# A change to a kernel

A Trainium2 kernel in raw Bass. Each change is traced through the code before it is run; then its result is given, and at the end why.

## The inputs

From the reference program:

~~~python
kernel_name = 'mk_seq_postln_d1_jaxref_r4_fa05a4'
~~~

The reference program's inputs, by name, type and shape:

~~~text
L0_attn_x: float32 [8, 1024, 256]
L0_attn_Wq: float32 [256, 256]
L0_attn_bq: float32 [256]
L0_attn_Wk: float32 [256, 256]
L0_attn_bk: float32 [256]
L0_attn_Wv: float32 [256, 256]
L0_attn_bv: float32 [256]
L0_attn_Wo: float32 [256, 256]
L0_attn_bo: float32 [256]
L0_ffn_router_w0: float32 [256, 32]
L0_ffn_wg0: float32 [32, 256, 128]
L0_ffn_wu0: float32 [32, 256, 128]
L0_ffn_wd0: float32 [32, 128, 256]
L0_ffn_router_w1: float32 [256, 32]
L0_ffn_wg1: float32 [32, 256, 128]
L0_ffn_wu1: float32 [32, 256, 128]
L0_ffn_wd1: float32 [32, 128, 256]
~~~

## The kernel

This version passes the check below. Parts that the changes do not touch are left out, as marked.

~~~python
import numpy as np
import math
import concourse.bass as bass
from concourse import mybir
from contextlib import ExitStack
F32, BF16, I32, U32 = mybir.dt.float32, mybir.dt.bfloat16, mybir.dt.int32, mybir.dt.uint32
F32R = mybir.dt.float32r
ALU, ACT, AX = mybir.AluOpType, mybir.ActivationFunctionType, mybir.AxisListType
P = 128
L, D, H, DH = 1024, 256, 16, 16
DC = D // P
G = 4
HALF = 512
KC = L // P
UPB = H // G
STEPS = (L // HALF) * KC
SPB = UPB * STEPS
# ... lines 18 to 32 left out
EPS = 1e-5
NE, HID, NG, TOPK = 32, 128, 2, 2
RSQRT_SEED = 0x5F3759DF
def n_tiles(tokens):
# ... lines 37 to 42 stand in the diff
    at, out = 0, {}
    for name, width in (("ident", P), ("iota", max(n_tiles(nb * L), nb * NE)), ("scan", KC), ("pid", 1), ("spots", TOPK)):
        out[name] = (at, width)
        at += width
# ... lines 47 to 55 left out
def schedule(nb):
    b_jobs, a_jobs = {}, {}
    put = lambda jobs, t, *job: jobs.setdefault(t, []).append(job)
# ... lines 59 to 62 left out
        for c, at in enumerate((start - 56, start - 24)):
# ... lines 64 to 70 left out
        at = chain_at(nb, b)
# ... lines 72 to 82 left out
        at = dict(O=22, norm=23, scale=38, T=48, L=50, x1=48, top2=55, exp=67, route=68, choose=69, marks=72, R=75, ranks=76,
                  rank_sums=77, choices=81)
        rate = 1
    else:
        at = dict(O=22, norm=23, scale=38, T=40, L=41, x1=40, top2=43, exp=45, route=46, choose=46, marks=47, R=48, ranks=49,
                  rank_sums=50, choices=52, table=53, E=55)
# ... lines 89 to 97 left out
ROW = D + 1
NSET = 5
SPILL = 3 * P
LISTS = NG * TOPK
QUARTERS = 4
QUARTER = L // QUARTERS
HEADS, LONE_HEADS = (0, 2, 1, 3), (0, 1, 2, 3)
MAX_STEPS, NORM_STEPS, TOP_STEPS, ROUTE_STEPS, RANK_STEPS = 2, 2 * KC + 13, 2 * KC * NG + 2, 8, 11
# ... lines 106 to 117 stand in the diff
    return nb * L - 2 * P
def region(nb):
    return P + home(nb)
# ... lines 121 to 124 left out
def program(nc, nb, dram, cols, width):
    b_jobs, a_jobs = schedule(nb)
    n_steps = SPB * nb
    first = min(b_jobs)
    steps_end = n_steps + PV_LAG
    n_units = UPB * nb
    n_blank = NG * NE // BLANK
    heads_of = lambda t: HEADS if t + LEAD < n_steps else LONE_HEADS
# ... lines 133 to 138 left out
    for t in range(first, steps_end):
        if 0 <= t < n_steps:
            for j in heads_of(t):
                b_no[("S", t, j)] = nb_all
# ... lines 143 to 146 left out
        if 0 <= t + LEAD < n_steps:
# ... lines 148 to 152 left out
        if t + LEAD == n_steps - 1:
            b_lone, a_lone = nb_all, na_all
    with ExitStack() as ctx:
        ps = lambda name, shape: ctx.enter_context(nc.psum_tensor(name, shape, F32))
        sem = lambda name: ctx.enter_context(nc.semaphore(name))
        class Region:
            def __init__(self, at, end):
                self.at, self.end = at, end
            def tensor(self, name, shape, dt=F32):
                t = nc.alloc_sbuf_tensor_at(name + "_sb", shape, dt, offset=self.at)
                self.at += -(-math.prod(shape[1:]) * (2 if dt == BF16 else 4) // 32) * 32
                assert self.at <= self.end, (name, self.at, self.end)
                return t
        kept = Region(SBUF_FROM, SBUF_TO)
        sb = kept.tensor
        keep = {
            "rank": sb("rank", [P, TOPK, NG, 2 * KC]),
            "expert": sb("expert", [P, TOPK, NG, 2 * KC]),
            "listed": sb("listed", [P, TOPK, NG, 2 * KC], I32),
            "weight": sb("weight", [P, TOPK, NG, nb * KC]),
            "spill": sb("spill", [P, NG, NE]),
            "counts": sb("counts", [P, nb + 1, NG, NE]),
            "consts": sb("consts", [P, width]),
            "place": sb("place", [P, TOPK, nb * KC], I32),
        }
        early_row = sb("early_row", [2, P], I32)
        WGU, WD, WE = NE * DC * 2 * HID, D, NE // WCHUNK
# ... lines 180 to 182 left out
        w0 = Region(w0_at, w1_at)
        sb = w0.tensor
        x_t = sb("x_t", [P, DC, L])
        w_q, w_k, w_v = (sb(n, [P, DC, D]) for n in ("w_q", "w_k", "w_v"))
# ... lines 187 to 193 left out
        w_o = sb("w_o", [P, DC, D])
# ... lines 195 to 199 left out
        w1 = Region(w1_at, t_at)
        sb = w1.tensor
        q_stack[1], k_stack[1] = sb("q_stack1", [P, PAIRS_U, L]), sb("k_stack1", [P, PAIRS_U, L])
        o_feat_at = w1.at
        o_feat[1] = sb("o_feat1", [P, DC, L])
        o_den = sb("o_den", [P, DC, L])
        y = sb("y", [P, KC, D])
        v_sb[1] = sb("v_sb1", [P, KC * H * VW + DH])
        logits = sb("logits", [P, KC * NG, NE])
        shifted = sb("shifted", [P, KC * NG * NE + KC * NG])
        top_val = sb("top_val", [P, KC * NG, 8])
        top_idx = sb("top_idx", [P, KC * NG, 8], U32)
        hot = [sb(f"hot{i}", [P, NG, KC, NE], BF16) for i in range(TOPK)]
        totals_at = w1.at
        totals, incl = (sb(n, [P, NG * NE * KC]) for n in ("totals", "incl"))
        den = sb("den", [P, H * L // P])
        denom = sb("denom", [P, KC * NG])
        stats, mean_var = sb("stats", [P, KC, 6]), sb("mean_var", [P, KC, 2])
        rstd, half_var, newton, shift = (sb(n, [P, KC]) for n in ("rstd", "half_var", "newton", "shift"))
        spilling = sb("spilling", [P, NG])
        tri_bf, ones_bf = (sb(n, [P, P], BF16) for n in ("tri_bf", "ones_bf"))
# ... lines 221 to 225 left out
        attn = Region(t_at, SBUF_TO)
        sb = attn.tensor
        x_rows = [sb(f"x_rows{i}", [P, ROW]) for i in range(2)]
        tiles_at = attn.at
        probs = [sb(f"probs{i}", [P, G, HALF]) for i in range(NPR)]
        o_raw = sb("o_raw", [P, 2, HALF])
        stage = [sb(f"stage{i}", [P, TOPK, ROW]) for i in range(2)]
        bo_row = sb("bo_row", [P, D])
        blank_row = sb("blank", [P, ROW])
        bias = sb("bias", [P, 3, DC])
        listed = keep["listed"]
# ... lines 237 to 240 left out
        x1_of = lambda b: x1_cols(parts[0][:, :, :].rearrange("p n l -> p (n l)") if b < nb - 2 else v_sb[b % 2][:, 0:KC * D])
        first_k_swapped = y[:, 0:L // D, :].rearrange("p t d -> p (t d)")
        swapped_of = lambda b, c, which: first_k_swapped if (b, c, which) == (0, 0, 1) else swapped_tile[:, :]
        ps_a = [ps(f"ps_a{i}", [P, 2, HALF]) for i in range(NAR)]
        ps_b = [ps(f"ps_b{i}", [P, HALF]) for i in range(NBR)]
        ps_o = ps("ps_o", [P, HALF])
# ... lines 247 to 268 left out
        s_pool, s_mask = sem("pool_step"), sem("upper_parts_made")
# ... lines 270 to 278 left out
        s_list = [sem(f"rows_listed{i}") for i in range(2)]
        s_table, s_owner = sem("table_step"), sem("owners_made")
        consts = keep["consts"]
# ... lines 282 to 285 left out
        pool_no = {}
        k_step = lambda b, c: SPB * b + (-48, -16)[c]
        pool_order = []
        for b in range(nb):
            for c in range(DC):
                pool_order.append((k_step(b, c), "split", (b, c)))
            pool_order.append((SPB * b + (57 if b < nb - 1 else SPB), "bias_y", (b,)))
            if b < nb - 1:
                pool_order.append((SPB * (b + 1) + 8, "norm_o", (b,)))
                pool_order.append((chain_at(nb, b)["choose"], "choose", (b,)))
# ... lines 296 to 305 left out
        listed_before = lambda b, t: 16 * (LISTS * (b * KC // 2 + (t // 2 if b < nb - 2 else 0)) + (TOPK * (t // 2) if b == nb - 2 else 0))
# ... lines 307 to 313 left out
        def rotate(eng, b, c, which):
# ... lines 315 to 319 left out
            eng.tensor_tensor(f[:, :], f[:, :], trig[:, 0, :], ALU.mult).then_inc(s_pool, 1)
            eng.tensor_tensor(swapped, swapped, trig[:, 1, :], ALU.mult).then_inc(s_pool, 1)
            eng.wait_ge(s_pool, at + 2)
            eng.tensor_tensor(f[:, :], f[:, :], swapped, ALU.add).then_inc(s_pool, 1)
        def lower(eng, b, c, which):
# ... lines 325 to 330 left out
            eng.tensor_tensor(parts[which][:, 1, :], feat[which][:, :], parts[which][:, 0, :],
                              ALU.subtract).then_inc(s_pool, 1)
        def upper(vec, b, c, which):
            n = b * DC + c
            vec.wait_ge(s_pool, pool_no[("split", (b, c))] + 3 * (which + 1))
# ... lines 336 to 343 left out
        def norm_o(eng, b):
# ... lines 345 to 347 left out
            for c in range(DC):
                o = o_feat[b % 2][:, c, :]
                eng.tensor_tensor(o, o, o_den[:, c, :], ALU.mult).then_inc(s_pool, 1)
                eng.wait_ge(s_pool, at + 2 * c + 1)
                eng.tensor_scalar(o, o, bias[:, 2, c:c + 1], None, ALU.add).then_inc(s_pool, 1)
        def choose(pool, b):
# ... lines 354 to 361 left out
            pool.tensor_scalar(keep["weight"][:, 0, :, tile], by(denom[:, :]), 0.5, None, ALU.mult).then_inc(s_route, 1)
            for kk in range(TOPK):
                pool.tensor_copy(keep["expert"][:, kk, :, half], by(top_idx[:, :, kk])).then_inc(s_route, 1)
            pool.wait_ge(s_route, at + 5)
            pool.tensor_tensor(keep["weight"][:, 1, :, tile], by(exps[:, n * NE:]),
                               keep["weight"][:, 0, :, tile], ALU.mult).then_inc(s_route, 1)
        def rank_sums(pool, b):
# ... lines 369 to 375 left out
            pool.tensor_tensor(get(totals[:, :]), get(totals[:, :]),
                              keep["counts"][:, b, :, :].unsqueeze(3).to_broadcast([P, NG, NE, KC]), ALU.add).then_inc(s_rank, 1)
            pool.wait_ge(s_rank, at + 4)
            pool.tensor_tensor(keep["counts"][:, b + 1, :, :], keep["counts"][:, b, :, :],
                              get(incl[:, :])[:, :, :, KC - 1], ALU.add).then_inc(s_rank, 1)
# ... lines 381 to 397 left out
        def spread_inverse(eng, b, heads):
            if b:
                eng.wait_ge(s_pool, norm_o_done(b - 1))
# ... lines 401 to 417 left out
        def attention_sync(sp):
# ... lines 419 to 425 left out
            def swap(b, c, which):
                sp.wait_ge(s_bdrain, b_no[("QK"[which], b, c, QUARTERS - 1)] + 1)
                if which == 1 and (b, c) != (0, 0):
                    sp.wait_ge(s_pool, pool_no[("split", (b, c))] + 3)
                elif (b, c) != (0, 0):
                    sp.wait_ge(s_pool, split_done(b * DC + c - 1))
# ... lines 432 to 434 left out
            def parts_out(b, c, which):
                sp.wait_ge(s_pool, pool_no[("split", (b, c))] + 7 + which)
# ... lines 437 to 439 left out
            def first_stack():
                first_part(sp, 1, 0)
                sp.wait_ge(s_pool, SPLIT_STEPS)
                first_part(sp, 1, 1)
            def stack(u):
# ... lines 445 to 447 left out
                if u >= NSTK:
                    sp.wait_ge(s_bfill, b_no[("S", STEPS * (u - NSTK + 1) - 1, heads_of(STEPS * (u - NSTK + 1) - 1)[-1])] + 1)
# ... lines 450 to 491 left out
            def residual(b):
# ... lines 493 to 495 left out
                else:
                    sp.wait_ge(s_pool, SPLIT_STEPS)
# ... lines 498 to 502 left out
            def stage_in(b, t):
                m = b * KC + t
                sp.wait_ge(s_x1, 16 * (b + 1))
                if m >= 2:
                    sp.wait_ge(s_list[t % 2], listed_before(b, t))
                sp.dma_start(stage[t % 2][:, :, 0:D], dram["x1"][m * P:(m + 1) * P, :].unsqueeze(1).to_broadcast([P, TOPK, D])
                             ).then_inc(s_stage[t % 2], 16)
            def first_gate_up(c):
                sp.wait_ge(s_bfill, b_no[("V", nb - 1, KC - 1)] + 1)
                sp.wait_ge(s_pool, split_done(nb * DC - 1))
                sp.wait_ge(s_parts, 16 * 2 * nb * DC)
                if c >= 6:
                    sp.wait_ge(s_bfill, b_no[("S", STEPS * (n_units - 2) - 1, heads_of(STEPS * (n_units - 2) - 1)[-1])] + 1)
                load_gate_up(sp, 0, c)
            def first_down(c):
                if c < 4:
                    sp.wait_ge(s_bfill, b_no[("S", STEPS * (n_units - 1) - 1, heads_of(STEPS * (n_units - 1) - 1)[-1])] + 1)
                elif c < 6:
# ... lines 521 to 524 left out
            def first_rows():
                for n in range(2):
                    load_rows(sp, n)
            turns = []
            for i in range(n_blank):
                turns.append(((i + 1) * (n_steps - 8) / (n_blank + 1) + 0.5, 9, blank, (i,)))
            for b in range(nb):
                for c in range(DC):
                    t = k_step(b, c)
                    turns.append((t + 1, 0, swap, (b, c, 0)))
                    turns.append((t + 3, 0, swap, (b, c, 1)))
                    turns.append((t + 13, 0, parts_out, (b, c, 0)))
                    turns.append((t + 14, 0, parts_out, (b, c, 1)))
                    for g in (2 * c, 2 * c + 1):
                        u = UPB * b + g
                        if u:
                            turns.append((max(t + 15, STEPS * (u - 2) + 1), 1, stack, (u,)))
                        else:
                            turns.append((t + 12, 0, first_stack, ()))
                turns.append((SPB * b + 54, 4, residual, (b,)))
                if b + 1 < nb:
                    turns.append((SPB * (b + 1) + 3, 4, den_in, (b,)))
                    turns.append((SPB * (b + 1) + 6, 4, den_out, (b,)))
                    turns.append((chain_at(nb, b)["x1"], 5, x1_out, (b,)))
                    turns.append((SPB * b + 3, 6, next_x, (b + 1,)))
                    for t in range(KC):
                        at, rate = list_at(nb, b, t)
                        turns.append((at - 1.5 * LISTS / rate, 7, stage_in, (b, t)))
            for u in range(n_units):
                turns.append((STEPS * u - 3, 2, max_row, (u,)))
                if u + 1 < n_units:
                    turns.append((STEPS * (u + 1) + 2, 3, o_out, (sp, u)))
            start = SPB * (nb - 1)
            for c, at in enumerate((5, 8, 11, 14, 17, 20, 33, 35)):
# ... lines 559 to 565 stand in the diff
        def attention_gpsimd(pool):
            for i in range(NSTK):
                for n, lo in enumerate((SIDE // 2, SIDE + SIDE // 2)):
                    pool.memset(k_stack[i][lo:lo + SIDE // 2, :, :], -1.0).then_inc(s_ones, 1)
# ... lines 570 to 579 left out
            for _, name, args in pool_order:
                if name == "split" and args == (0, 0):
                    pool.wait_ge(s_pool, SPLIT_STEPS)
                elif name == "split":
# ... lines 584 to 587 left out
                elif name == "bias_y":
                    b, = args
                    pool.wait_ge(s_y, FIRST_Y + 16 * (b + 1))
                    pool.tensor_tensor(y[:, :, :], y[:, :, :], bo_row[:, :].unsqueeze(1).to_broadcast([P, KC, D]),
                                       ALU.add).then_inc(s_pool, 1)
                elif name == "norm_o":
                    norm_o(pool, *args)
                elif name == "choose":
                    choose(pool, *args)
                elif name == "rank_sums":
                    rank_sums(pool, *args)
                elif name == "list":
# ... lines 600 to 606 left out
                    pool.tensor_copy(rows[:, :, D:ROW].bitcast(I32), keep["place"][:, :, m:m + 1]).then_inc(s_marked, 1)
                    pool.wait_ge(s_marked, m + 1)
                    step, rate = list_at(nb, b, t)
                    for n, (g, kk) in enumerate((g, kk) for g in range(NG if b < nb - 2 else 1) for kk in range(TOPK)):
                        pool.wait_ge(s_pv, min(step - 1 + n // rate, n_steps))
                        scatter_rows(pool, rows[:, kk, :], g, kk, listed[:, kk, g, at:at + 1], dram).then_inc(s_list[t % 2], 16)
        def attention_scalar(act):
            filled = [0]
            def first_stack():
                first_part(act, 0, 0)
                act.wait_ge(s_pool, SPLIT_STEPS - 1)
# ... lines 618 to 622 left out
            def features(which, b, c, q):
                src = arrived()
                if q == 0 and (b, c) != (0, 0):
                    act.wait_ge(s_pool, split_done(b * DC + c - 1))
                act.activation(feat[which][:, q * QUARTER:(q + 1) * QUARTER], src[:, 0:QUARTER], ACT.Identity,
                               bias=bias[:, which, c:c + 1]).then_inc(s_bdrain, 1)
            def values(b, i):
# ... lines 630 to 632 left out
                act.activation(v_sb[b % 2][:, i * H * VW:(i + 1) * H * VW].rearrange("p (h d) -> p h d", d=VW)[:, :, 0:DH],
                               src[:, 0:D].rearrange("p (h d) -> p h d", d=DH), ACT.Copy).then_inc(s_bdrain, 1)
# ... lines 635 to 647 left out
            for t in range(first, steps_end):
                if t == k_step(0, 0) + 1:
                    first_stack()
                for k in range(2):
                    if 0 <= t < n_steps:
                        for j in heads_of(t)[2 * k:2 * k + 2]:
# ... lines 654 to 656 left out
                            act.activation(probs[t % NPR][:, j, :], src[:, :], ACT.Exp,
                                           scale=float(DH) ** -0.5).then_inc(s_bdrain, 1)
# ... lines 659 to 685 left out
        def attention_tensor(pe):
# ... lines 687 to 735 left out
            def project_out(b, i):
                out = a_tile()
                pe.wait_ge(s_pool, norm_o_done(b))
# ... lines 739 to 783 left out
            def pv(t):
# ... lines 785 to 787 left out
                pe.wait_ge(s_bdrain, b_no[("S", t, heads_of(t)[-1])] + 1)
# ... lines 789 to 830 left out
        def attention_vector(vec):
# ... lines 832 to 836 left out
            def add_heads(b, i):
                src = arrived()
                vec.wait_ge(s_pool, pool_no[("bias_y", (b,))] + 1)
                vec.tensor_tensor(y[:, i, :], src[:, 0, 0:D], y[:, i, :], ALU.add).then_inc(s_adrain, 1)
# ... lines 841 to 901 left out
            def route(b):
# ... lines 903 to 905 left out
                vec.tensor_reduce(denom[:, :], exps[:, 0:n * NE].rearrange("p (a e) -> p a e", e=NE), AX.X, ALU.add).then_inc(s_route, 1)
# ... lines 907 to 929 left out
            def ranks_of_choices(b):
# ... lines 931 to 935 left out
                vec.tensor_reduce(keep["rank"][:, 0, :, half], ii, AX.X, ALU.add).then_inc(s_rank, 1)
                yield 6
                vec.tensor_reduce(keep["rank"][:, 1, :, half], rr, AX.X, ALU.add).then_inc(s_rank, 1)
                yield 6
                vec.wait_ge(s_rank, at + 10)
                if b >= 2:
                    for i in range(2):
                        vec.wait_ge(s_list[i], 16 * LISTS * KC // 2 * (b - 1))
                vec.scalar_tensor_tensor(listed[:, :, :, half], keep["expert"][:, :, :, half], float(region(nb)),
                                         keep["rank"][:, :, :, half], ALU.mult, ALU.add).then_inc(s_rank, 1)
# ... lines 946 to 956 left out
            chores.append((chain_at(nb, nb - 2)["table"], 7, early_table()))
            def between(t):
                room = 4 if 0 <= t + LEAD < n_steps else 1 << 30
# ... lines 960 to 970 left out
            vec.memset(keep["counts"][:, 0, :, :], float(P)).then_inc(s_set, 1)
            for kk in range(TOPK):
                vec.tensor_scalar(keep["place"][:, kk, :], con("iota")[:, 0:nb * KC], float(TOPK * P), con("spots")[:, kk:kk + 1],
# ... lines 974 to 983 left out
            for t in range(first, steps_end):
                ta = t + LEAD
                if 0 <= ta < n_steps:
# ... lines 987 to 989 left out
                    for k in range(2):
                        src = arrived()
                        vec.tensor_reduce(maxima[u % 2][:, 1 - k, i:i + 1], src[:, :, :].rearrange("p a q -> p (a q)"), AX.X,
                                          ALU.max).then_inc(s_adrain, 1)
                between(t)
                for name, *args in a_jobs.get(t, []):
                    if name == "O":
                        add_heads(*args)
                    elif name == "L":
                        take_logits(*args)
                    elif name == "R":
# ... lines 1001 to 1004 left out
        tiles = Region(tiles_at, SBUF_TO)
        sb = tiles.tensor
        x_rows += [sb(f"x_rows{i}", [P, ROW]) for i in range(2, NXG)]
        x_cols = [sb(f"x_cols{i}", [P, DC, P]) for i in range(NXT)]
# ... lines 1009 to 1015 stand in the diff
        spare = sb("spare", [P, 2, NG, P])
        owner_row = [sb(f"owner_row{g}", [4, P], I32) for g in range(NG)]
# ... lines 1018 to 1023 stand in the diff
        down_at = lambda g: (WE if g == 0 else 0) * WD
        acc = w_gu[0][:, :].rearrange("p (t d) -> p t d", d=D)
        pair_of = lambda x: x.rearrange("p (k d) -> p k d", k=TOPK)
        ring = [b[:, :, 0:D] for b in back[0:NBK]] + [pair_of(w_d[:, (NE * WD + i * TOPK * D):(NE * WD + (i + 1) * TOPK * D)]) for i in range(2)]
        at_end = [pair_of(w_gu[1][:, i * TOPK * D:(i + 1) * TOPK * D]) for i in range(KC)]
        cut_room = Region(w1_at, w1_at + 16 * L)
        ones = cut_room.tensor("ones", [P, P])
        cuts_in = [cut_room.tensor(f"cuts_in{h}", [P, P]) for h in range(2)]
        spare_at = cut_room.tensor("spare_at", [P, 2])
        def table_room(room, S, halves):
            return dict(whole=room("whole", [P, S], I32), bounds=room("bounds", [P, NE + S]), ones=room("table_ones", [P, S]),
                        width=room("width", [P, S]), ends=room("ends", [P, S]), off=room("off", [P, S]),
                        below=room("below", [P, halves, S]), picked=room("picked", [P, halves, S]),
                        **{name: room("table_" + name, [P, halves, NE]) for name in ("mine", "part")},
# ... lines 1038 to 1050 stand in the diff
            below, picked = (k[x][:, :, 0:S] for x in ("below", "picked"))
            ids, seg, base, first, held, moved = (k[x][:, :] for x in ("ids", "seg", "base", "first", "held", "moved"))
            part = k["part"][:, :, :]
            each = lambda x, n: x.unsqueeze(1).to_broadcast([P, halves, n])
            of_tile = lambda x, n: x.unsqueeze(2).to_broadcast([P, halves, n])
            expert = early_owner[:, 0:1] if early else owner_of[g][:, 0, :]
            row = early_owner[:, 1:2] if early else owner_of[g][:, 1, :]
            def step(ins):
                ins.then_inc(s_table, 1)
                table_steps[0] += 1
                vec.wait_ge(s_table, table_steps[0])
            step(vec.memset(ones_s, 1.0))
            yield
# ... lines 1064 to 1072 stand in the diff
            yield
            step(vec.tensor_scalar(whole, whole, 7, None, ALU.arith_shift_right))
            yield
            step(vec.tensor_copy(bounds[:, NE:NE + S], whole))
            yield
            step(vec.tensor_tensor(width, bounds[:, NE:NE + S], bounds[:, 0:S], ALU.subtract))
            yield
            step(vec.tensor_tensor_scan(ends, ones_s, width, 0.0, ALU.mult, ALU.add))
            yield
            step(vec.tensor_tensor(off, ends, bounds[:, NE:NE + S], ALU.subtract))
            yield
            for h in range(halves):
                step(vec.tensor_scalar(ids[:, h:h + 1], con("pid"), float(h * P), None, ALU.add))
            yield
            step(vec.tensor_tensor(below, each(ends, S), of_tile(ids, S), ALU.is_le))
            yield
            step(vec.tensor_reduce(seg, below, AX.X, ALU.add))
            yield
            step(vec.tensor_scalar(seg, seg, float(S - 1), None, ALU.min))
            yield
            step(vec.tensor_tensor(below, each(con("iota")[:, 0:S], S), of_tile(seg, S), ALU.is_equal))
            yield
            step(vec.tensor_tensor(picked, below, each(off, S), ALU.mult))
# ... lines 1096 to 1107 stand in the diff
            yield
            step(vec.tensor_tensor(first, ids, base, ALU.subtract))
            yield
            step(vec.tensor_scalar(first, first, float(P), float(2 * P), ALU.mult, ALU.add))
            yield
            if not early:
                step(vec.tensor_tensor(part, mine, each(keep["counts"][:, nb, g, :], NE), ALU.mult))
                yield
                step(vec.tensor_reduce(held, part, AX.X, ALU.add))
                yield
                step(vec.tensor_tensor(part, mine, each(keep["spill"][:, g, :], NE), ALU.mult))
                yield
                step(vec.tensor_reduce(moved, part, AX.X, ALU.add))
                yield
                step(vec.tensor_tensor(held, first, held, ALU.min))
                yield
                step(vec.scalar_tensor_tensor(moved, held, float(region(nb)), moved, ALU.is_gt, ALU.mult))
                yield
                step(vec.tensor_tensor(again_of[g][:, :], first, held, ALU.subtract))
                yield
                step(vec.tensor_tensor(first, held, moved, ALU.add))
                yield
            step(vec.scalar_tensor_tensor(row, expert, float(region(nb)), first, ALU.mult, ALU.add))
            yield
            vec.tensor_scalar(row, row, float(-P), None, ALU.add).then_inc(s_owner if early else s_cuts, 1)
# ... lines 1133 to 1138 left out
        for job, slot in ([(("O", i), O_AT + i) for i in range(KC)] + [(("T", i), T_AT + i) for i in range(KC // 2)]
                          + [(("L", i), L_AT + i) for i in range(KC // 2)] + [(("R", i), R_AT + i) for i in range(2)]
                          + [((name, g), OWNER_AT[g] + i) for g in range(NG) for i, name in ((0, "W"), (2, "C"))]):
# ... lines 1142 to 1144 left out
        assert OWNER_AT[0] + 2 < EARLY - NXG
        uses = []
        for t in range(TT):
            b, i = divmod(t, KC)
            uses.append((NT + FIRST_AT + 2 * t, 0, t))
            uses.append((NT + n_covered(b) + LAST_AT + (2 if b < nb - 2 else 1) * i, 1, t))
# ... lines 1151 to 1165 left out
        s_x = [sem(f"x_rows_in{i}") for i in range(NXG)]
# ... lines 1167 to 1169 left out
        s_placed = [sem(f"y_placed{i}") for i in range(NY)]
        s_again, s_remarked = [sem(f"stage_again{i}") for i in range(2 * NBK)], sem("stage_remarked")
        s_listed = [sem(f"stage_listed{i}") for i in range(2 * NBK)]
# ... lines 1173 to 1177 left out
        last_order = [*range(NBK, KC), *range(NBK)]
        relist = [(1, nb - 2, t) for t in range(KC)] + [(g, nb - 1, t) for g in range(NG) for t in last_order]
        staged_at = [t if b == nb - 1 else t % NBK for _, b, t in relist]
        use_of_place = [staged_at[:m + 1].count(staged_at[m]) for m in range(len(relist))]
        def attention_over(eng):
            eng.wait_ge(s_pv, n_steps)
# ... lines 1184 to 1194 left out
        def placed(eng, n):
            eng.wait_ge(s_placed[n % NY], 16 * (n // NY + 1))
        def stored(eng, n):
            for i in range(NY):
# ... lines 1199 to 1209 left out
        def owners_known(eng, n):
            if n == 0:
                eng.wait_ge(s_adrain, na_all)
            elif n == EARLY:
                eng.wait_ge(s_cdrain, c_no["W", 0] + 1)
            elif n == NT:
                eng.wait_ge(s_cdrain, c_no["W", 1] + 1)
        def load_rows(sp, n):
            g = n // NT
            owners_known(sp, n)
# ... lines 1220 to 1228 stand in the diff
                all_listed(sp, 3 * KC)
            if n >= NXG:
                sp.wait_ge(s_tx, n - NXG + 1)
                sp.wait_ge(s_spot, n - NXG + 1)
            row, _, at, col = owner_at(n)
            at = sp.value_load(row[at:at + 1, col:col + 1], min_val=0, max_val=list_rows(nb) - P)
            sp.dma_start(x_rows[n % NXG][:, :], dram["rows"][g][bass.ds(at, P), :]).then_inc(s_x[n % NXG], 16)
        def finish_sync(sp):
            def load_stage(m):
# ... lines 1238 to 1241 left out
                sp.dma_start(back[i][:, :, 0:D], dram["x1"][n * P:(n + 1) * P, :].unsqueeze(1).to_broadcast([P, TOPK, D])
                             ).then_inc(s_again[i], 16)
            def chain():
# ... lines 1245 to 1249 left out
                sp.dma_start(den[:, :], dram["den"][b].rearrange("h (a l) -> (h a) l", a=P // H)).then_inc(s_den, 16)
                yield DEN_AT
                sp.wait_ge(s_recip, b + 1)
# ... lines 1253 to 1259 stand in the diff
            def stages():
                for m in range(KC):
                    yield 1 + 4 * m
                    load_stage(m)
                for m in range(KC, 2 * KC):
                    yield STAGE_AT + m - KC
# ... lines 1266 to 1268 left out
            def weights():
                for i, c in enumerate((0, 1, 4, 5, 6, 7, 2, 3)):
                    yield W1_AT + 6 * i
# ... lines 1272 to 1274 left out
                    if c == 2:
                        all_listed(sp, 3 * KC - NBK)
# ... lines 1277 to 1319 left out
        def finish_gpsimd(pool):
            def place_y(n):
                pool.wait_ge(s_yr, n + 1)
                pool.indirect_dma_start(dram["y"][n // NT],
                                        bass.IndirectOffsetOnAxis(ap=spot[n % NSP][:, :], axis=0),
                                        y_rows[n % NY][:, :], None).then_inc(s_placed[n % NY], 16)
            def mark(m):
# ... lines 1327 to 1329 left out
                pool.tensor_copy(back[i][:, :, D:ROW].bitcast(I32), keep["place"][:, :, n:n + 1]).then_inc(s_remarked, 1)
# ... lines 1331 to 1334 left out
            def listing():
# ... lines 1336 to 1342 left out
                for m in range(KC, 2 * KC):
                    yield MARK_AT + (m - KC) // 2
                    mark(m)
                pool.wait_ge(s_remarked, 2 * KC)
                for m in range(KC, 2 * KC):
                    yield LIST_AT[0] + 2 * (m - KC)
                    if m == KC:
                        pool.wait_ge(s_rank, RANK_STEPS * (nb - 1) + LAST_RANK_STEPS)
                    scatter(m, 0)
# ... lines 1352 to 1360 stand in the diff
                place_y(n)
                run(n)
        def finish_scalar(act):
            b = nb - 1
            def columns(n):
# ... lines 1366 to 1368 left out
                if n - NXT + 1 > 0:
                    act.wait_ge(s_gu, n - NXT + 1)
                act.activation(x_cols[n % NXT][:, :, :], ps_x[n % 2][:, 0:DC, :], ACT.Copy).then_inc(s_xc, 1)
            def silu(n):
                act.wait_ge(s_gu, n + 1)
                if n >= NGU:
                    act.wait_ge(s_hid, n - NGU + 1)
                act.activation(gate[n % NGU][:, :], ps_g[n % NGU][:, 0:HID], ACT.Silu).then_inc(s_silu, 1)
            def rows_out(m):
                act.wait_ge(s_down, m + 1)
                if m >= NY:
                    placed(act, m - NY)
                act.activation(y_rows[m % NY][:, :], y_bank(m)[:, 0:D], ACT.Copy).then_inc(s_yr, 1)
            def drains():
                for i in range(KC // 2):
                    yield T_AT + i + 1
                    act.wait_ge(s_cfill, c_no[("T", i)] + 1)
                    act.activation(x1_of(b)[:, 2 * i:2 * i + 2, :, :], ps_id[:, :].rearrange("p (a b c) -> p a b c", a=2, b=DC),
                                   ACT.Copy).then_inc(s_cdrain, 1)
            def chain():
# ... lines 1389 to 1398 stand in the diff
                act.wait_ge(s_top, TOP_STEPS * b + KC * NG + 2)
                act.activation(exps[:, :], shifted[:, :], ACT.Exp).then_inc(s_eexp, 1)
            def finish():
# ... lines 1402 to 1430 left out
        def finish_tensor(pe):
            b = nb - 1
            def transpose_x(n):
                if n == 0:
                    attention_over(pe)
                pe.wait_ge(s_x[n % NXG], 16 * (n // NXG + 1))
                if n - 1 > 0:
                    pe.wait_ge(s_xc, n - 1)
                for dc in range(DC):
                    ins = pe.transpose(ps_x[n % 2][:, dc, :], x_rows[n % NXG][:, dc * P:(dc + 1) * P], con("ident"))
                ins.then_inc(s_tx, 1)
            def gate_up(n, e):
# ... lines 1443 to 1445 left out
                elif g == 1 and i < NE and i % WE == 0:
# ... lines 1447 to 1450 left out
                for dc in range(DC):
                    ins = pe.matmul(ps_g[n % NGU][:, 0:2 * HID], x_cols[n % NXT][:, dc, :],
# ... lines 1453 to 1460 left out
            def down(n, e):
# ... lines 1462 to 1464 left out
                elif g == 1 and i < NE and i % WE == 0:
# ... lines 1466 to 1469 left out
                elif n > 0:
                    pe.wait_ge(s_yr, n if n <= TWO_Y else n - 1)
                pe.matmul(y_bank(n)[:, 0:D], hidden_t[n % 2][:, :], w_d[:, bass.ds(e * D + down_at(g), D)],
# ... lines 1473 to 1539 left out
        def finish_vector(vec):
# ... lines 1541 to 1546 left out
            def drains():
                for i in range(KC):
                    yield O_AT + i + 1
                    drained("O", i)
                    if i == 0:
                        vec.wait_ge(s_pool, pool_no[("bias_y", (b,))] + 1)
                    vec.tensor_tensor(y[:, i, :], ps_id[:, 0:D], y[:, i, :], ALU.add).then_inc(s_cdrain, 1)
# ... lines 1554 to 1575 left out
            def chain():
# ... lines 1577 to 1623 left out
                vec.tensor_reduce(denom[:, :], exps[:, 0:n_log * NE].rearrange("p (a e) -> p a e", e=NE), AX.X, ALU.add).then_inc(s_route, 1)
# ... lines 1625 to 1649 left out
                vec.tensor_tensor(get(totals[:, :]), get(totals[:, :]),
                                  keep["counts"][:, b, :, :].unsqueeze(3).to_broadcast([P, NG, NE, KC]), ALU.add).then_inc(s_rank, 1)
                vec.tensor_tensor(keep["counts"][:, nb, :, :], keep["counts"][:, b, :, :],
                                  get(incl[:, :])[:, :, :, KC - 1], ALU.add).then_inc(s_rank, 1)
# ... lines 1654 to 1659 left out
                vec.scalar_tensor_tensor(move[:, :, :], keep["counts"][:, nb, :, :], float(region(nb)), number, ALU.is_gt,
                                         ALU.mult).then_inc(s_spill, 1)
                vec.wait_ge(s_spill, 1)
                vec.tensor_reduce(spilling[:, :], move[:, :, :], AX.X, ALU.max).then_inc(s_spill, 1)
# ... lines 1664 to 1666 left out
                vec.tensor_scalar(move[:, :, :], move[:, :, :], float(SPILL), float((NE + 1) * region(nb) - home(nb)), ALU.mult, ALU.add).then_inc(s_spill, 1)
                vec.wait_ge(s_spill, 4)
                vec.scalar_tensor_tensor(move[:, :, :], number, float(-region(nb)), move[:, :, :], ALU.mult, ALU.add).then_inc(s_spill, 1)
# ... lines 1670 to 1672 left out
                vec.tensor_scalar(far, rr, float(region(nb)), None, ALU.is_ge).then_inc(s_rank, 1)
# ... lines 1674 to 1684 left out
                vec.tensor_reduce(keep["rank"][:, 0, :, half], ii, AX.X, ALU.add).then_inc(s_rank, 1)
                yield R_AT + 7
                vec.wait_ge(s_rank, at + 10)
                vec.tensor_reduce(keep["rank"][:, 1, :, half], rr, AX.X, ALU.add).then_inc(s_rank, 1)
                vec.wait_ge(s_rank, at + 12)
                for i in range(2):
                    vec.wait_ge(s_list[i], listed_before(b - 1, KC))
                vec.scalar_tensor_tensor(listed[:, :, :, half], keep["expert"][:, :, :, half], float(region(nb)),
                                         keep["rank"][:, :, :, half], ALU.mult, ALU.add).then_inc(s_rank, 1)
# ... lines 1694 to 1696 left out
                for g in range(NG):
# ... lines 1698 to 1704 left out
                    for h in range(2):
                        vec.tensor_scalar(cuts_in[h][:, :], con("ident"), again_of[g][:, h:h + 1], None, ALU.mult).then_inc(s_cuts, 1)
                        vec.tensor_scalar(spare_at[:, h:h + 1], con("pid"), float(tokens * TOPK + h * P * P), None, ALU.add).then_inc(s_table, 1)
# ... lines 1708 to 1713 left out
            def tile_work(n):
                if n < N:
# ... lines 1716 to 1722 left out
                    if n < EARLY:
                        vec.tensor_copy(spot[n % NSP][:, :], place).then_inc(s_spot, 1)
# ... lines 1725 to 1804 left out
def inverse_root(vec, s_done, at, var, rstd, half_var, scratch):
# ... lines 1806 to 1808 left out
    vec.tensor_scalar(rstd[:, :].bitcast(I32), half_var[:, :].bitcast(I32), 1, None, ALU.arith_shift_right).then_inc(s_done, 1)
    yield 1
    vec.wait_ge(s_done, at + 2)
    vec.tensor_scalar(rstd[:, :].bitcast(I32), rstd[:, :].bitcast(I32), -1.0, float(RSQRT_SEED), ALU.mult, ALU.add).then_inc(s_done, 1)
# ... lines 1813 to 1877 left out
    nb = arrays["x"].shape[0]
# ... lines 1879 to 1884 left out
~~~

## The check

Each version is built for the chip and then run in the instruction-level simulator with its race detector on. The run must end, and the outputs must be finite and agree with the reference within bounds. A version can fail by a data race, a semaphore race, a deadlock, NaN or inf, wrong values, a read of memory that it has not written, or a refusal by the build. The simulator fills memory that was never written with NaN and refuses most reads of bytes that still belong to an earlier tile.

## Change 1, to the kernel above

~~~diff
--- before.py
+++ after.py
@@ -37,6 +37,8 @@
     return (tokens * TOPK + NE * (P - 1)) // P
 def n_early(tokens):
     return -(-((tokens - L) * TOPK - NE * (P - 1)) // P)
+def n_first(nb):
+    return -(-((nb - 2) * L * TOPK - NE * (P - 1)) // P)
 def n_covered(b):
     return ((b + 1) * L * TOPK + NE * (P - 1)) // P
 def const_layout(nb):
@@ -106,12 +108,12 @@
 SPLIT_STEPS = 8
 SPILL_STEPS = 5
 LAST_RANK_STEPS = 13
-NXG, NXT, NY, NBK = 8, 3, 6, 4
-NSP = 2 * NY
+NXG, NXT, NY, NBK, NSP = 8, 3, 8, 4, 12
 DEN_AT, NORM_AT, O_AT, SCALE_AT, T_AT, L_AT, TOP_AT, R_AT = 2, 10, 15, 26, 27, 31, 36, 44
-OWNER_AT, LIST_AT, MARK_AT, STAGE_AT, W1_AT = (58, 68), (51, 84), 41, 33, 84
+OWNER_AT, LIST_AT, MARK_AT, STAGE_AT, W1_AT = (58, 68), (51, 76), 41, 33, 84
 FIRST_AT, LAST_AT, ADD_LAG = 9, 7, 4
 AHEAD = 8
+FIRST_ROWS_AT = 57.6
 NGU, HT_LAG, DOWN_LAG = 3, 2, 3
 TWO_Y = OWNER_AT[1] + 4
 def home(nb):
@@ -559,7 +561,7 @@
                 turns.append((start + at, 8, first_gate_up, (c,)))
             for c, at in ((4, 37), (5, 38), (6, 46), (7, 47), (0, 49), (1, 50), (2, 51), (3, 52)):
                 turns.append((start + at, 8, first_down, (c,)))
-            turns.append((n_steps - 0.5, 9, first_rows, ()))
+            turns.append((start + FIRST_ROWS_AT, 9, first_rows, ()))
             turns.sort(key=lambda x: (x[0], x[1]))
             for _, _, transfer, args in turns:
                 transfer(*args)
@@ -1009,7 +1011,7 @@
         gate = [sb(f"gate{i}", [P, HID]) for i in range(NGU)]
         hidden = [sb(f"hidden{i}", [P, HID]) for i in range(NGU)]
         hidden_t = [sb(f"hidden_t{i}", [P, P]) for i in range(2)]
-        y_rows = [sb(f"y_rows{i}", [P, D]) for i in range(NY)]
+        y_rows = [sb(f"y_rows{i}", [P, D]) for i in range(NY - 2)]
         back = [sb(f"back{i}", [P, TOPK, ROW]) for i in range(NBK)]
         more = Region(o_feat_at, o_feat_at + 16 * L)
         back += [more.tensor(f"back{i}", [P, TOPK, ROW]) for i in range(NBK, 2 * NBK)]
@@ -1018,6 +1020,7 @@
         spot = [sb(f"spot{i}", [P, 1], I32) for i in range(NSP)]
         stats2, mean_var2 = sb("stats2", [P, 2, KC, 6]), sb("mean_var2", [P, 2, KC, 2])
         rstd2, half_var2, newton2, shift2 = (sb(n, [P, 2, KC]) for n in ("rstd2", "half_var2", "newton2", "shift2"))
+        y_rows += [sb(f"y_rows{i}", [P, D]) for i in range(NY - 2, NY)]
         weights0, weights1 = Region(w0_at, w1_at), Region(w1_at, t_at)
         w_gu = [weights0.tensor("w_gu0", [P, WGU]), weights1.tensor("w_gu1", [P, WGU])]
         w_d = weights0.tensor("w_d", [P, (NE + WE) * WD])
@@ -1038,13 +1041,13 @@
                         **{name: room("table_" + name, [P, halves]) for name in ("ids", "seg", "base", "first", "held", "moved")})
         early_room = Region(totals_at, totals_at + 16 * HALF)
         early_owner = early_room.tensor("early_owner", [P, 2])
-        early_table_room = table_room(lambda name, *x: early_room.tensor("early_" + name, *x), NE, 1)
+        early_table_room = table_room(lambda name, *x: early_room.tensor("early_" + name, *x), (nb - 1) * NE, 1)
         table_of_all = table_room(cut_room.tensor, nb * NE, 2)
         owner_of = [cut_room.tensor(f"owner{g}", [P, 2, 2]) for g in range(NG)]
         again_of = [cut_room.tensor(f"again{g}", [P, 2]) for g in range(NG)]
         table_steps = [0]
         def owner_table(vec, g, early):
-            S, halves = (NE, 1) if early else ((2 * NE, 2) if g == 0 else (nb * NE, 2))
+            S, halves = ((nb - 1) * NE, 1) if early else (nb * NE, 2)
             k = early_table_room if early else table_of_all
             whole, ones_s, width, ends, off = (k[x][:, 0:S] for x in ("whole", "ones", "width", "ends", "off"))
             bounds = k["bounds"]
@@ -1064,9 +1067,10 @@
             step(vec.memset(bounds[:, 0:NE], 0.0))
             yield
             if g == 0:
-                step(vec.tensor_scalar(whole[:, 0:NE], keep["counts"][:, nb - 1, 0, :], float(P), float(-P), ALU.max, ALU.add))
+                step(vec.tensor_scalar(whole[:, 0:(nb - 1) * NE].rearrange("p (b e) -> p b e", e=NE), keep["counts"][:, 1:nb, 0, :],
+                                       float(P), float(-P), ALU.max, ALU.add))
                 if not early:
-                    step(vec.tensor_scalar(whole[:, NE:S], keep["counts"][:, nb, 0, :], float(P), -1.0, ALU.max, ALU.add))
+                    step(vec.tensor_scalar(whole[:, (nb - 1) * NE:S], keep["counts"][:, nb, 0, :], float(P), -1.0, ALU.max, ALU.add))
             else:
                 step(vec.tensor_scalar(whole.rearrange("p (b e) -> p b e", e=NE), keep["counts"][:, 1:nb + 1, 1, :], float(P + 1), -1.0,
                                        ALU.max, ALU.add))
@@ -1096,12 +1100,9 @@
             yield
             step(vec.tensor_reduce(base, picked, AX.X, ALU.add))
             yield
-            if S == NE:
-                mine = below
-            else:
-                mine = k["mine"][:, :, :]
-                step(vec.tensor_reduce(mine, below.rearrange("p h (b e) -> p h e b", e=NE), AX.X, ALU.add))
-                yield
+            mine = k["mine"][:, :, :]
+            step(vec.tensor_reduce(mine, below.rearrange("p h (b e) -> p h e b", e=NE), AX.X, ALU.add))
+            yield
             step(vec.tensor_tensor(part, mine, each(con("iota")[:, 0:NE], NE), ALU.mult))
             yield
             step(vec.tensor_reduce(expert, part, AX.X, ALU.add))
@@ -1220,9 +1221,12 @@
             if n == 0:
                 sp.wait_ge(s_blank, 16 * (n_blank + NG))
                 for i in range(2):
-                    sp.wait_ge(s_list[i], listed_before(nb - 2, KC))
+                    sp.wait_ge(s_list[i], listed_before(nb - 3, KC))
             elif n == 2:
                 attention_over(sp)
+            elif n == n_first(nb):
+                for i in range(2):
+                    sp.wait_ge(s_list[i], listed_before(nb - 2, KC))
             elif n == EARLY:
                 all_listed(sp, 2 * KC)
             elif n == NT:
@@ -1253,7 +1257,7 @@
                 sp.dma_start(dram["inv"][b].rearrange("h (a l) -> (h a) l", a=P // H), den[:, :]).then_inc(s_den, 16)
                 yield DEN_AT + 1
                 spread_inverse(sp, b, range(0, H, 2))
-                yield SCALE_AT + 3
+                yield SCALE_AT + 4
                 sp.wait_ge(s_scaled, KC * nb)
                 sp.dma_start(dram["x1"][b * L:(b + 1) * L, :].rearrange("(t p) d -> p t d", p=P),
                              y[:, :, :]).then_inc(s_x1, 16)
@@ -1352,9 +1356,9 @@
                     yield LIST_AT[0] + 2 * (m - KC) + 1
                     scatter(m, 1)
                 for m in range(2 * KC, 3 * KC):
-                    yield LIST_AT[1] + 4 * (m - 2 * KC)
+                    yield LIST_AT[1] + 8 * (m - 2 * KC)
                     scatter(m, 0)
-                    yield LIST_AT[1] + 4 * (m - 2 * KC) + 2
+                    yield LIST_AT[1] + 8 * (m - 2 * KC) + 4
                     scatter(m, 1)
             run = paced(listing())
             for n in range(N):
@@ -1389,10 +1393,10 @@
                 for i in range(4):
                     yield DEN_AT + 3 + i
                     spread_inverse(act, b, range(4 * i + 1, 4 * i + 4, 2))
-                for i in range(2):
+                for i in range(KC // 2):
                     yield SCALE_AT + i
                     act.wait_ge(s_norm, NORM_STEPS * nb)
-                    for a in range(4 * i, 4 * i + 4):
+                    for a in (2 * i, 2 * i + 1):
                         act.activation(y[:, a, :], y[:, a, :], ACT.Identity, bias=shift[:, a:a + 1],
                                        scale=rstd[:, a:a + 1]).then_inc(s_scaled, 1)
                 yield TOP_AT + 1
~~~

### Trace

1. Inventory, in diff order.
 - `n_first(nb)` is new.
 - NY goes 6→8, and NSP is fixed at 12. `LIST_AT[1]` goes 84→76, and `FIRST_ROWS_AT` is 57.6.
 - The `first_rows` turn moves from `n_steps - 0.5` to start + 57.6 on the sync queue.
 - `y_rows` is split into 6 early tensors and 2 later ones.
 - `early_table_room` is built with S = (nb-1)*NE instead of NE.
 - `owner_table` uses S = (nb-1)*NE (early) or nb*NE. `whole` is filled from `counts[:, 1:nb, 0, :]`, and `mine` is always reduced.
 - `load_rows` waits for less at n = 0, and more at `n_first`.
 - x1 output moves from SCALE_AT+3 to +4. The list pace goes from 4 to 8 per tile. The normalising drains are split into four pairs.

2. Value of nb. The printed assert is `OWNER_AT[0] + 2 < EARLY - NXG`, so EARLY > 68. If EARLY is `n_early`, nb=7 gives (12288-4064)/128 = 64.25, so 65, and fails. nb=8 gives (14336-4064)/128 = 80.25, so 81, and passes. Two halves of 128 tiles also fit: `n_tiles` = (16384+4064)//128 = 159. The working value is nb=8.

3. `n_first`: (6*2048-4064)/128 = 64.25, so 65. After six batches, full tiles number at least ceil(64.25) = 65, so tiles 0..64 need only batches 0..5. `listed_before(nb-3, KC)` = 16*(4*(5*4+4)) = 1536 per semaphore, covering exactly those six batches. At n=65 the wait for `listed_before(nb-2, KC)` returns. The values 0, 2, 65 and 81 do not collide in the elif chain. This closes.

4. Does the earlier `first_rows` turn block a transfer that its own wait needs? It waits on `s_blank`, `na_all` and the lists of batch 5. The last blank turn is below n_steps-8, so before 56 within the last batch. Residual is at 54 and `first_down` ends at 53. `stage_in` for batch nb-2 may fall later (`list_at` is left out), but load 0 does not wait for that batch's list. Load 1 likewise has no such wait. Whether an A job waits on those stages is in left-out lines; none printed does. No cycle is shown.

5. Table arithmetic. Segments are now (b, e) pairs, seven batches early. `width = bounds[NE:NE+S] - bounds[0:S]` is each expert's growth per batch, `ends` is its running sum, and `off = ends - whole`. Tile number minus off is the tile index within the expert. For the middle segment (3, e), `bounds[0:S]` at that column is `whole` of (2, e), as wanted. The last batch uses `max(count, P) - 1`, a rounding up. `mine` sums the one-hot over b, giving the expert one-hot. `iota` is max(159, 256) = 256 wide, so it covers S=256. The arithmetic is right.

6. Table space. `cut_room` is 16384 bytes. Before the table: 512+1024+32 = 1568. With S=256: five rows of 1024 = 5120, bounds 1152, below and picked 2*2048 = 4096, mine and part 512, six small 192. The sum is 12640 plus owners 128. `table_of_all` already had this size, so it fits.

7. The early room starts at `totals_at` and may run 16*HALF = 8192 bytes. With S=224 its tensors end at: early_owner 32, whole 928, bounds (256 floats) 1952, ones 2848, width 3744, ends 4640, off 5536, below 6432, picked 7328, mine and part 7584, six small 7776. The assert in `Region.tensor` accepts 7776 ≤ 8192. Before, with S=32, the end was 32+128+256+128*6+256+192 = 1632, wholly inside `totals`.

8. What else owns those bytes? From `totals_at` in w1: totals 0..2048, incl ..4096, den (128 floats) ..4608, denom ..4672, stats ..4864, mean_var ..4928, four statistics tensors ..5056, spilling ..5088, tri_bf ..5344, ones_bf ..5600. So `ends` lies over den, `off` over stats, rstd and all of tri_bf, and `below` over the end of ones_bf.

9. Which of these are still live? The early table runs at `chain_at(nb, nb-2)["table"]`, after batch 6's ranks. den, denom, stats and rstd are refilled for batch 7 in the finish (`sp.dma_start(den[:, :], ...)`, the reduce into `denom`). totals and incl are recomputed there. tri_bf and ones_bf are different: constants, by name a triangle and a ones matrix for the prefix sums and totals of `hot`. Only one set is allocated, and batch 7's ranks come in the finish after the early table. Their fill and matmul lines are left out. No printed line refills them after the table.

10. Effect if they are not refilled: `off` values such as 5.0, read as BF16 pairs, give 0 and 5. Those are finite but wrong weights. On a chip, batch 7's prefix sums, ranks, `counts[:, nb]` and listed rows would become wrong. The table writer reaches them through the ordinary rank chain, with PE's batch-6 reads finished before ranks are taken, so no race is required.

11. y and spot rings. Eight `y_rows` over eight `s_placed` semaphores: `placed(act, m - NY)` waits for the prior use, 16*(n//8+1). spot has 12 places. Tile n rewrites place n-12; `rows_out(n-4)` waits for placement n-12, while the vector's own guard is among the left-out lines. The new ratio is 12 against 8, so it stays open, but a guard written with NSP would close it. The two late tensors keep the same shape; the attn region total cannot be formed.

12. Remaining edits. Four pairs cover a = 0..7, eight increments of `s_scaled`, so `KC * nb` is met. x1 output still waits for it. The list's last trip is 76+56+4 = 136 < 159, before the end of group 0. `all_listed` gates the consumers.

13. Weighing. The wait changes hold on the printed lines. The strongest suspicion is the early table growing from 1632 to 7776 bytes, over `tri_bf` and `ones_bf`, which the last batch's ranking should still need. The forecast is finite but wrong results, with an out-of-range row index as the second possibility. The reservation is the left-out fill of those constants.

Verdict before the run: it gives wrong values (chance of passing: 36 in 100).

### Result

The version failed with a data race.

~~~text
RaceCondition: Single-core race (core 0)
WRITE(spot0_sb_150) without proper synchronization with prior op READ(stage1_sb_112) that updates rows_listed1 to 1648, but this WRITE only waited on rows_listed1 >= 1600. The prior op is SDMA packets on SWDGE queue 0 (qPoolDynamic) engines 0,1,2,3,4,5,6,7,8,9,10,11,12,13,14,15 (#206 on engine 0).
Prior Instruction I-8669 :  PL DMACopy out=[dt.float32@rows_dram0_set:[[257, 258816], [1, 257]]] in=[dt.float32@stage1_sb_112_set:[[514, 128], [1, 257]], dt.int32@listed_sb_51_set+7:[[64, 128], [1, 1]], R[Pool_last_index_8667]] queue=qPoolDynamic mode=Copy oob_is_err=True cce_op=AluOpType.bypass single_packet=False ant_dge_precooked=False  update:S[rows_listed1]+=16
Current Instruction I-48757 : DVE TensorCopy wait:S[gate_made]>=1 out=[dt.int32@spot0_sb_150_set:[[1, 128], [1, 1]]] in=[dt.int32@x_rows0_sb_105_set+256:[[257, 128], [1, 1]]]  update:S[spot_made]++1
~~~

## Trying a fix

`spot0` is first written by the vector queue for tile 0, over bytes of `stage1`. The scatter reading `stage1` raises `rows_listed1` to 1648, while the writer knows only 1600. `listed_before(nb - 2, KC)` is 1664, but the edited wait at n == 0 asks only for `listed_before(nb - 3, KC)`, 1536; n == 2 does not restore it. Load 0 may stay early, so the vector queue must supply the missing wait before its first spot. The same slip likely recurs elsewhere. With three `probs`, `y_rows6` and `y_rows7` reach `bo_row`, so the last `bias_y` read also needs ordering. Step 8's table covers `tri_bf` and `ones_bf`; starting it at `top_val` keeps its 7776 bytes below both.

~~~diff
--- before.py
+++ after.py
@@ -210,4 +210,5 @@
         logits = sb("logits", [P, KC * NG, NE])
         shifted = sb("shifted", [P, KC * NG * NE + KC * NG])
+        early_table_at = w1.at
         top_val = sb("top_val", [P, KC * NG, 8])
         top_idx = sb("top_idx", [P, KC * NG, 8], U32)
@@ -220,4 +221,5 @@
         rstd, half_var, newton, shift = (sb(n, [P, KC]) for n in ("rstd", "half_var", "newton", "shift"))
         spilling = sb("spilling", [P, NG])
+        early_table_end = w1.at
         tri_bf, ones_bf = (sb(n, [P, P], BF16) for n in ("tri_bf", "ones_bf"))
         router = sb("router", [P, DC, NG * NE])
@@ -1040,5 +1042,5 @@
                         **{name: room("table_" + name, [P, halves, NE]) for name in ("mine", "part")},
                         **{name: room("table_" + name, [P, halves]) for name in ("ids", "seg", "base", "first", "held", "moved")})
-        early_room = Region(totals_at, totals_at + 16 * HALF)
+        early_room = Region(early_table_at, early_table_end)
         early_owner = early_room.tensor("early_owner", [P, 2])
         early_table_room = table_room(lambda name, *x: early_room.tensor("early_" + name, *x), (nb - 1) * NE, 1)
@@ -1725,4 +1727,8 @@
                         placed(vec, n - NSP)
                     place = x_rows[n % NXG][:, D:ROW].bitcast(I32)
+                    if n == 0:
+                        for i in range(2):
+                            vec.wait_ge(s_list[i], listed_before(nb - 2, KC))
+                        vec.wait_ge(s_pool, pool_no[("bias_y", (nb - 1,))] + 1)
                     if n < EARLY:
                         vec.tensor_copy(spot[n % NSP][:, :], place).then_inc(s_spot, 1)
~~~

Both list semaphores reach 1664 before any spot, and later `y_rows` writes follow through the hidden tiles. Neither new wait depends on vector tile work, so no cycle is seen. The table gets 3072 + 5088 = 8160 bytes for 7776. New risks are a left-out batch-6 reader of `top_idx` or `hot`, and a batch-6 list operation that needs a left-out vector step. Another early writer over the stages could still surface. These weigh less than the closed faults. Chance of passing: 66 in 100.

The patched version passed the check.

The run confirms that the listed race is gone; the patched version was not run on a chip. The patch cures the fault: the DMA reads finish before any spot is written, and loads 0 and 1 keep their earlier turn. It gives up overlap at tile 0, where `bias_y` is awaited although `y_rows6` comes later; `rows_out(6)` could hold that wait. The count of `probs` is left out, but by the printed sizes only three put `spot0` inside `stage1`, as the message has it. The lasting use of `tri_bf` is a guess at left-out lines. No run tested the `bias_y` wait or the table move alone.

## Why change 1 failed

The rule, from the message and from the skill pages on DMA completion semaphores, is that an engine may overwrite overlaid bytes only after the DMA that reads them has completed. Before the change, the larger list wait ahead of row load 0 gave it to everything that follows that load, although load 0 itself touches none of the staged bytes. On a chip the scatter could send an altered row element, so harm is possible (not run).

The trace in hindsight. Step 3 went wrong. It showed that "tiles 0..64 need only batches 0..5" and ended "This closes". It checked what load 0 reads in DRAM. It did not check what the removed wait guarded in SBUF, although `Region(tiles_at, SBUF_TO)` and the scatter from `rows[:, kk, :]` are printed.

Step 11 treated `spot` as a ring question, and passed over the two late `y_rows` as "the same shape" without asking what lay beneath them.

Step 13 repeats the fault of step 3 with "The wait changes hold on the printed lines", and the verdict named wrong values where the run reported a data race.

Step 4 puts the last `first_down` at 53; it is 52.

Steps 7 and 8 are sound arithmetic: `early_off` covers `tri_bf`. But step 8 stops at byte 5600 of a table that ends at 7776. The patch's context prints `router` next, at 5600 to 6112, so the larger table covered it too. Whether that gives wrong values, as steps 9 and 10 suspect, no run showed: the patched version moved the table in the same try that removed the race.

To carry over. When a change weakens or delays a wait because the data is not needed yet, list every buffer that later work overlays on memory the awaited DMAs still read or write, and find the wait or other ordering that covers each one.
